# Time-mix and channel-mix token block followed by routed and shared experts

A Trainium2 kernel in raw Bass, and a series of changes to it. Each change is traced through the code, then its result is given.

The kernel takes 2048 tokens of width 512 through five stages, working in four blocks of 512 tokens up to stage 3. Stages 1 and 2 do the time and channel mixing and store the normalised rows `h` into the DRAM scratch `h_d`; stage 3 runs the shared expert, builds the routing tables and stores each token's expert shares beside its `h` row. Stage 4 walks up to 96 slot tiles of 128 rows, 12 to a pass: Pool gathers rows of `h_d` into a ring of six `xg` tiles, TensorE, ScalarE and VectorE run the owning expert, and Pool adds the scaled rows into `res_d` and `shx_d`. Stage 5 adds those two tensors and stores the output. Buffers sit at fixed SBUF offsets and are reused between stages, and hand-counted semaphores, some started with a credit, order all engines and DMAs.

## The inputs

The reference program's inputs, by name, type and shape:

~~~text
L0_attn_x: float32 [1, 2048, 512]
L0_attn_ln1_g: float32 [512]
L0_attn_ln1_b: float32 [512]
L0_attn_ln2_g: float32 [512]
L0_attn_ln2_b: float32 [512]
L0_attn_tm_g: float32 [512]
L0_attn_tm_b: float32 [512]
L0_attn_time_decay: float32 [512]
L0_attn_time_first: float32 [512]
L0_attn_Wk: float32 [512, 512]
L0_attn_Wv: float32 [512, 512]
L0_attn_Wr: float32 [512, 512]
L0_attn_Wo: float32 [512, 512]
L0_attn_bo: float32 [512]
L0_attn_cm_g: float32 [512]
L0_attn_cm_b: float32 [512]
L0_attn_Wck: float32 [512, 2048]
L0_attn_Wcv: float32 [2048, 512]
L0_attn_Wcr: float32 [512, 512]
L0_ffn_gate_w: float32 [512, 32]
L0_ffn_e_bias: float32 [32]
L0_ffn_Wu: float32 [32, 512, 256]
L0_ffn_Wd: float32 [32, 256, 512]
L0_ffn_Wsu: float32 [512, 1024]
L0_ffn_Wsd: float32 [1024, 512]
~~~

## The kernel

This version passes the check below. Parts that the changes do not touch are left out, as marked.

~~~python
import concourse.bass as bass
from concourse import mybir
from contextlib import ExitStack
F = mybir.dt.float32
R = mybir.dt.float32r
HALF = mybir.dt.float16
I32 = mybir.dt.int32
U32 = mybir.dt.uint32
ALU = mybir.AluOpType
ACT = mybir.ActivationFunctionType
AX = mybir.AxisListType.X
P = 128
T, H = 2048, 512
NT = T // P
BT = 4
NB = NT // BT
BLK = BT * P
C = H // P
CI = 2048
NCI = CI // P
SI = 1024
NSI = SI // P
E, EI, TOPK, GROUPS = 32, 256, 4, 4
ROUTE_SCALE = 2.5
EPS_OUT, EPS_IN = 1e-5, 1e-12
SLOT_TILES = T * TOPK // P + E
GROUP = 12
GROUP_MUL, GROUP_SHIFT = (1 << 17) // GROUP + 1, 17
PACK = 6
OWNER_BITS = 5
assert E == 1 << OWNER_BITS and SLOT_TILES % GROUP == 0 and GROUP % 4 == 0
assert all(n * GROUP_MUL >> GROUP_SHIFT == n // GROUP and n * GROUP_MUL < 1 << 24 for n in range(SLOT_TILES))
KB = 1024
SBUF0 = 16512
class Steps:
    def __init__(self, engine, sem, base=0):
        self.engine, self.sem, self.base, self.k = engine, sem, base, 0
    def do(self, instruction):
        self.k += 1
        instruction.then_inc(self.sem, 1)
        return self.k
    def sync(self, apart=False):
        (wait_apart if apart else type(self.engine).wait_ge)(self.engine, self.sem, self.base + self.k)
def wait_apart(engine, sem, value):
    engine.wait_ge(sem, value)
    engine.nop(nofuse=True)
def program(nc, a, out, scratch):
    ctx = ExitStack()
    sem_names = {}
    def sem(name):
        if name not in sem_names:
            sem_names[name] = ctx.enter_context(nc.semaphore(name))
        return sem_names[name]
    def at(name, shape, dt, kb):
        return nc.alloc_sbuf_tensor_at(name, shape, dt, offset=SBUF0 + int(kb * KB))
    with ctx:
        z_d = scratch("z_d", [T, H])
        wcv_d = scratch("wcv_d", [NCI, P, 2 * H])
        h_d = scratch("h_d", [T, H + E])
        hT_d = scratch("hT_d", [NB, P, 2, C, BLK])
        res_d, shx_d = (scratch(name, [T + 2 * P, H]) for name in ("res_d", "shx_d"))
        z_rows, xp_rows, h_rows = (m.rearrange("(b j p) d -> b p j d", j=BT, p=P) for m in (z_d, res_d[0:T], h_d[:, 0:H]))
        share_rows = h_d[:, H:H + E].rearrange("(n p) e -> p n e", p=P)
        shx_rows = shx_d[0:T].rearrange("(b j p) d -> b p j d", j=BT, p=P)
        spare_rows = [m[T:T + 2 * P].rearrange("(n p) (u d) -> p n u d", p=P, u=2) for m in (res_d, shx_d)]
        ident = at("ident", [P, P], F, 200.5)
        onesq = at("onesq", [P, P], F, 201)
        sbc = at("sbc", [P, H], F, 201.5)
        tf = at("tf", [P, C], F, 203.5)
        omtf = at("omtf", [P, C], F, 203.53125)
        ages = at("ages", [P, NT], F, 203.5625)
        mean0 = at("mean0", [P, NT], F, 203.625)
        rstd0 = at("rstd0", [P, NT], F, 203.6875)
        zrow = at("zrow", [P, H], HALF, 203.75)
        nsc = at("nsc", [P, 16, BT], F, 204.75)
        nsci = at("nsci", [P, 2, BT], I32, 205)
        bns = at("bns", [P, BT, 6], F, 205.0625)
        bna = at("bna", [P, BT, 2], F, 205.1875)
        tri = at("tri", [P, P], F, 205.25)
        wck = [at(f"wck_{s}", [P, C, CI], R, 32 * n) for n, s in enumerate(("hi", "lo"))]
# ... lines 81 to 103 left out
        f2 = at("f2", [P, BT, H], F, 120)
        hb = at("hb", [P, BT, H], F, 128)
        xcT = [at(f"xcT_{s}", [P, C, BLK + 1], R, 136 + 8.0625 * n) for n, s in enumerate(("hi", "lo"))]
        rc = at("rc", [P, BT, H], F, 152.5)
# ... lines 108 to 110 left out
        gw = [at(f"gw_{s}", [P, C, E], R, 180.5 + 0.5 * n) for n, s in enumerate(("hi", "lo"))]
        gwf = at("gwf", [P, C, E], F, 181.5)
        sgT = at("sgT", [E, BLK], F, 182)
        tmp = at("tmp", [P, BT, H], F, 186)
# ... lines 115 to 133 left out
        slot_i = at("slot_i", [P, TOPK, NT], I32, 184.6875)
        share = at("share", [P, NT, E], F, 158.5)
        ends_i = at("ends_i", [P, E], I32, 185.1875)
        owner_i = at("owner_i", [P, SLOT_TILES], I32, 185.3125)
        passes_i = at("passes_i", [P, 2], I32, 185.6875)
        ids = at("ids", [P, SLOT_TILES], I32, 206.0)
        rows_i = at("rows_i", [P, SLOT_TILES], I32, 206.5)
        spare = at("spare", [P, SLOT_TILES], F, 207)
        hot_f = at("hot_f", [P, NT, SLOT_TILES], HALF, 96)
        wu4 = at("wu4", [P, 4, C * EI], F, 120)
        wd4 = at("wd4", [P, 4, EI // P * H], F, 136)
        XRING, YRING = 6, 4
        xg = [at(f"xg{n}", [P, H + E], F, 2.125 * n + (96 if n < 3 else 64)) for n in range(XRING)]
        xT4 = at("xT4", [P, 2, C * P], F, 0)
        a4 = at("a4", [P, 2, EI], F, 8)
        aT4 = at("aT4", [P, 2, 2, EI], R, 10)
        yo = at("yo", [P, YRING, H], F, 14)
        wds = at("wds", [P, 2, 2, EI // P * H], R, 34)
        idc = at("idc", [P, GROUP + 4], I32, 103.5)
        idy = at("idy", [P, GROUP], I32, 103.625)
        last = [at(f"last{n}", [P, 8, NT // 8 * H], F, kb) for n, kb in enumerate((104, 64))]
        bank = [ctx.enter_context(nc.psum_tensor(f"bank{i}", [P, 512], F)) for i in range(8)]
        block = ctx.enter_context(nc.Block())
        RSQRT_STEPS = 3 + 9
        def rsqrt(dve, st, v, y):
            half, t = nsci[:, 0], nsc[:, 15]
            st.do(nc.vector.tensor_scalar(half, v.bitcast(I32), 1, None, ALU.logical_shift_right))
            st.sync()
            st.do(nc.vector.tensor_scalar(nsci[:, 1], half, -1.0, float(0x5F3759DF), ALU.mult, ALU.add))
            st.sync()
            st.do(nc.vector.tensor_copy(y, nsci[:, 1].bitcast(F)))
            for _ in range(3):
                st.sync()
                st.do(nc.vector.scalar_tensor_tensor(out=t, in0=y, scalar=-0.5, in1=y, op0=ALU.mult, op1=ALU.mult))
                st.sync()
                st.do(nc.vector.tensor_tensor(t, t, v, ALU.mult))
                st.sync()
                st.do(nc.vector.scalar_tensor_tensor(out=y, in0=t, scalar=1.5, in1=y, op0=ALU.add, op1=ALU.mult))
            st.sync()
        STATS_STEPS = 2 * BT + 1
        NORM_A = STATS_STEPS + 2 * RSQRT_STEPS + 6
        NORM_B = STATS_STEPS + RSQRT_STEPS + 3 * BT - 1
        S1 = NORM_A + NORM_B
        def stats(dve, st, src, eps):
            for j in range(BT):
                st.do(nc.vector.bn_stats(bns[:, j], src[:, j]))
            st.sync(apart=True)
            for j in range(BT):
                st.do(nc.vector.bn_aggr(bna[:, j], bns[:, j]))
            st.sync()
            st.do(nc.vector.tensor_scalar(nsc[:, 1], bna[:, :, 1], eps, None, ALU.add))
            st.sync()
        def dve_norms_a(dve, b):
            st = Steps(dve, sem("s1_dve"), b * S1)
            dve.wait_ge(sem("x_in"), 16 * b + 16)
            stats(dve, st, xb, EPS_OUT)
            rsqrt(dve, st, nsc[:, 1], nsc[:, 2])
            mean_b, rstd_b = mean0[:, bass.ds(b * BT, BT)], rstd0[:, bass.ds(b * BT, BT)]
            st.do(nc.vector.tensor_scalar(mean_b, bna[:, :, 0], 1.0, None, ALU.mult))
            st.do(nc.vector.tensor_scalar(rstd_b, nsc[:, 2], 1.0, None, ALU.mult))
            st.do(nc.vector.tensor_tensor(nsc[:, 3], nsc[:, 2], nsc[:, 2], ALU.mult))
            st.sync()
            st.do(nc.vector.tensor_tensor(nsc[:, 3], nsc[:, 3], bna[:, :, 1], ALU.mult))
            st.sync()
            st.do(nc.vector.tensor_scalar(nsc[:, 3], nsc[:, 3], EPS_IN, None, ALU.add))
            st.sync()
            rsqrt(dve, st, nsc[:, 3], nsc[:, 4])
            st.do(nc.vector.tensor_tensor(nsc[:, 4], nsc[:, 4], nsc[:, 2], ALU.mult))
            st.sync()
            assert st.k == NORM_A, (st.k, NORM_A)
        def dve_norms_b(dve, b):
            st = Steps(dve, sem("s1_dve"), b * S1 + NORM_A)
            for j in range(BT):
                i = nc.vector.scalar_tensor_tensor(out=x1[:, j], in0=xb[:, j], scalar=bna[:, j, 0:1],
                                                   in1=g1b[:, 0], op0=ALU.subtract, op1=ALU.mult)
                i.then_inc(sem("x_free"), 1) if j == BT - 1 else st.do(i)
            dve.wait_ge(sem("x_free"), b + 2)
            for j in range(BT):
# ... lines 212 to 276 left out
        def act_decay(act, b):
            wait_apart(act, sem("m_done"), b + 1)
            for j in range(BT):
                nc.scalar.activation(dec[:, j], tdb[:], ACT.Exp,
                                     scale=ages[:, bass.ds(b * BT + j, 1)]).then_inc(sem("dec_in"), 1)
        def act_wck(act, b):
            wait_apart(act, sem("raw_in"), 32 * b + 32)
            nc.scalar.activation(wck[0][:, bass.ds(b, 1)].rearrange("p a n -> p (a n)"), raw[:],
                                 ACT.Copy).then_inc(sem("whi"), 1)
# ... lines 286 to 343 left out
        def pe_block1(pe, b, last=False):
# ... lines 345 to 352 left out
            for j in range(BT):
                pe.wait_ge(sem("dec_in"), b * BT + j + 1)
                for c in range(C):
                    i = nc.tensor.matmul(bank[c][:], xln[:, j, c * P:(c + 1) * P], dec[:, j], start=False,
                                         stop=last and j == BT - 1)
            i.then_inc(sem("m_fin" if last else "m_done"), 1)
            pe.wait_ge(sem("wlo"), 1)
            pe.wait_ge(sem("mixlo_in"), b * C + C + 4)
# ... lines 361 to 391 left out
        def split_product(dst, lhs, rhs, n):
            parts = [(0, 0), (0, 1), (1, 0)]
            for c in range(n):
                for k, (l, r) in enumerate(parts):
                    i = nc.tensor.matmul(dst, lhs(l, c), rhs(r, c), start=c == 0 and k == 0,
                                         stop=c == n - 1 and k == 2)
            return i
        def vec(name):
            return a[name].partition_broadcast(P)
        x_rows = a["L0_attn_x"][0].rearrange("(b j p) d -> b p j d", j=BT, p=P)
        wck_rows = a["L0_attn_Wck"].rearrange("(c p) n -> c p n", p=P)
        wcv_rows = a["L0_attn_Wcv"].rearrange("(g c p) n -> g p c n", c=C, p=P)
        def square(name):
            return a[name].rearrange("(c p) n -> p c n", p=P)
        def stage1_sync(sp):
            sp.dma_start(xb[:], x_rows[0]).then_inc(sem("x_in"), 16)
            for n, v in enumerate(("ln1_g", "ln1_b", "tm_g", "tm_b")):
                sp.dma_start(g1b[:, n], vec(f"L0_attn_{v}")).then_inc(sem("par_in"), 16)
            sp.dma_start(tdb[:], vec("L0_attn_time_decay")).then_inc(sem("par_in"), 16)
            sp.dma_start(bob[:], vec("L0_attn_bo")).then_inc(sem("par_in"), 16)
            sp.dma_start(tf[:], a["L0_attn_time_first"].rearrange("(c p) -> p c", p=P),
                         allow_slow_non_contiguous=True).then_inc(sem("par_in"), 16)
            sp.dma_start(raw[:].rearrange("p (c n) -> p c n", c=C), square("L0_attn_Wr")).then_inc(sem("raw_in"), 16)
            for name, credit in (("x_free", 1), ("xt_free", 1), ("xt_in", 2), ("z_free", 2), ("zo_st0", 16),
                                 ("zo_st1", 16), ("wst", 16)):
                sp.sem_inc(sem(name), credit)
            sp.wait_ge(sem("wlo"), 1)
            sp.dma_start(raw[:], wck_rows[0]).then_inc(sem("raw_in"), 16)
            sync_tokens(sp, 1)
            with sp.Fori(0, NB - 2) as b:
                sync_block1(sp, b, tokens=True)
            sync_block1(sp, NB - 2)
            sync_block1(sp, NB - 1, last=True)
        def sync_tokens(sp, b):
            wait_apart(sp, sem("x_free"), b + 1)
            sp.dma_start(xb[:], x_rows[bass.ds(b, 1)].rearrange("a p j d -> p (a j) d")).then_inc(sem("x_in"), 16)
# ... lines 428 to 446 left out
        def store_wcv(sp, b):
            sp.dma_start(wcv_d[bass.ds(b * C, C)].rearrange("c p m -> p c m"),
                         stage[:].bitcast(F).rearrange("p c s n -> p c (s n)")).then_inc(sem("wst"), 16)
        def sync_squares(sp):
            sp.wait_ge(sem("xln_in"), NB * BT)
            sp.dma_start(wv[:], square("L0_attn_Wv")).then_inc(sem("wv_in"), 16)
            sp.wait_ge(sem("dec_in"), NB * BT)
            sp.dma_start(wo[:], square("L0_attn_Wo")).then_inc(sem("wo_in"), 16)
        def sync_ahead(sp):
            sp.wait_ge(sem("m_fin"), 1)
            sp.dma_start(f1[:, 0], x_rows[0]).then_inc(sem("x2_in"), 16)
            sp.wait_ge(sem("xt_free"), NB + 1)
            sp.wait_ge(sem("zo_st0"), 32 + 16)
            sp.wait_ge(sem("zo_st1"), 32 + 16)
            sp.dma_start(f2[:], z_rows[0]).then_inc(sem("zl_in"), 16)
            sp.dma_start(raw[:].rearrange("p (c n) -> p c n", c=C), square("L0_attn_Wcr")).then_inc(sem("raw_in"), 16)
            for n, v in enumerate(("ln2_g", "ln2_b", "cm_g", "cm_b")):
                sp.dma_start(g2b[:, n], vec(f"L0_attn_{v}")).then_inc(sem("par2_in"), 16)
            sp.wait_ge(sem("x2_in"), 16)
            sp.dma_start(f1[:, 1], x_rows[1]).then_inc(sem("x2_in"), 16)
        TH_AT = 3
        FRONT, TAIL = 4 * BT + 2 * (STATS_STEPS + RSQRT_STEPS) + 3 * BT, STATS_STEPS + RSQRT_STEPS
        def xx(b, j):
            return f1[:, bass.ds(b & 1, 1), j].rearrange("p a d -> p (a d)")
        def dve_front_x(dve, b):
            st = Steps(dve, sem("front_dve"), b * FRONT)
            wait_apart(dve, sem("x2_in"), 16 * b + 16)
            if not isinstance(b, int):
                wait_apart(dve, sem("ht_st"), 16 * C * (b - 1) + 16)
                wait_apart(dve, sem("lg_in"), b - 1)
            for j in range(BT):
                st.do(nc.vector.tensor_scalar(tmp[:, j], xx(b, j), mean0[:, bass.ds(b * BT + j, 1)],
                                              rstd0[:, bass.ds(b * BT + j, 1)], ALU.subtract, ALU.mult))
            return st
        def dve_front(dve, b, st=None):
            if st is None:
# ... lines 483 to 490 left out
            for j in range(BT):
                st.do(nc.vector.tensor_tensor(xx(b, j), xx(b, j), f2[:, j], ALU.add))
            for n in (0, 2):
                stats(dve, st, f2, EPS_IN)
                rsqrt(dve, st, nsc[:, 1], nsc[:, 2])
                for j in range(BT):
                    st.do(nc.vector.scalar_tensor_tensor(out=f2[:, j], in0=f2[:, j], scalar=bna[:, j, 0:1],
                                                         in1=g2b[:, n], op0=ALU.subtract, op1=ALU.mult))
                st.sync()
                for j in range(BT):
                    i = nc.vector.scalar_tensor_tensor(out=f2[:, j], in0=f2[:, j], scalar=nsc[:, 2, j:j + 1],
                                                       in1=g2b[:, n + 1], op0=ALU.mult, op1=ALU.add)
                    st.do(i) if n == 0 else i.then_inc(sem("xc_in"), 1)
                if n == 0:
                    st.sync()
            dve.wait_ge(sem("xc_in"), b * BT + BT)
            assert st.k == FRONT, (st.k, FRONT)
        def dve_lo_xc(dve, b):
            for c in range(C):
                dve.wait_ge(sem("hiT_in"), b * C + c + 1)
                nc.vector.tensor_tensor(xcT[1][:, c, 1:BLK + 1], bank[6 + c % 2][:], xcT[0][:, c, 1:BLK + 1],
                                        ALU.subtract).then_inc(sem("loT_in"), 1)
        def dve_tail_a(dve, b):
            dve.wait_ge(sem("vc_done"), 2 + NCI * (b + 1))
            dve.wait_ge(sem("h_st"), 16 * b + 16)
            for j in range(BT):
                nc.vector.tensor_tensor(hb[:, j], rc[:, j], bank[j][:], ALU.mult).then_inc(sem("u_in"), 1)
        def dve_tail_b(dve, b):
            st = Steps(dve, sem("tail_dve"), b * TAIL)
            dve.wait_ge(sem("u_in"), 4 + b * BT + BT)
            for j in range(BT):
                nc.vector.tensor_tensor(xx(b, j), xx(b, j), hb[:, j], ALU.add).then_inc(sem("xp_in"), 1)
            wait_apart(dve, sem("xp_in"), b * BT + BT)
            stats(dve, st, f1[:, bass.ds(b & 1, 1)].rearrange("p a j d -> p (a j) d"), EPS_OUT)
            rsqrt(dve, st, nsc[:, 1], nsc[:, 2])
            for j in range(BT):
                nc.vector.tensor_scalar(hb[:, j], xx(b, j), bna[:, j, 0:1], nsc[:, 2, j:j + 1],
                                        ALU.subtract, ALU.mult).then_inc(sem("h_in"), 1)
            dve.wait_ge(sem("h_in"), b * BT + BT)
            assert st.k == TAIL, (st.k, TAIL)
        def dve_lo_h(dve, b):
            for c in range(C):
                dve.wait_ge(sem("hiTH_in"), b * C + c + 1)
                nc.vector.tensor_tensor(hT[c][:, 1], bank[6 + c % 2][:], hT[c][:, 0],
                                        ALU.subtract).then_inc(sem("loTH_in"), 1)
        def stage2_vector(dve, front):
            dve.wait_ge(sem("par2_in"), 16 * 4)
            dve_front(dve, 0, front)
            dve.wait_ge(sem("z_in"), NB * BT)
# ... lines 540 to 542 left out
            dve.wait_ge(sem("gwhi"), 1)
            nc.vector.tensor_tensor(gw[1][:], gwf[:], gw[0][:], ALU.subtract).then_inc(sem("gwlo"), 1)
            dve_front(dve, 1)
            with dve.Fori(1, NB - 1) as b:
# ... lines 547 to 560 left out
        def act_receptance(act, b):
            act.wait_ge(sem("zl_in"), 16 * b + 16)
            for j in range(BT):
                nc.scalar.activation(f2[:, j], f2[:, j], ACT.Sigmoid).then_inc(sem("zs_in"), 1)
        def act_hi_xc(act, b, first=False):
            act.wait_ge(sem("trT_in"), b * C + 1)
            if first:
                act.wait_ge(sem("carry2"), 2)
            else:
                for s in range(2):
                    nc.scalar.activation(xcT[s][:, :, 0:1], xcT[s][:, :, BLK:BLK + 1], ACT.Copy).then_inc(sem("carry2"), 1)
# ... lines 572 to 575 left out
        def act_rc(act, b):
            act.wait_ge(sem("u_in"), b * BT + 4)
            for j in range(BT):
                act.wait_ge(sem("rcp_in"), b * BT + j + 1)
                nc.scalar.activation(rc[:, j], bank[6 + j % 2][:], ACT.Sigmoid).then_inc(sem("rc_in"), 1)
        def act_inner(act, n, i, router=None):
            act.wait_ge(sem("kc_in"), n + 1)
            act.wait_ge(sem("klo_in"), n + 1)
            nc.scalar.activation(ra[:, i % 2], bank[4 + i % 2][:], ACT.Relu).then_inc(sem("kc_free"), 1)
            act.wait_ge(sem("kc_free"), n + 3)
            nc.scalar.activation(ra[:, i % 2], ra[:, i % 2], ACT.Square).then_inc(sem("sq"), 1)
# ... lines 587 to 591 left out
        def act_hi_h(act, b, c):
            act.wait_ge(sem("trH_in"), b * C + c + 1)
            act.wait_ge(sem("ht_st"), 16 * C * b + 16)
            nc.scalar.activation(hT[c][:, 0], bank[6 + c % 2][:], ACT.Copy).then_inc(sem("hiTH_in"), 1)
# ... lines 596 to 619 left out
        def stage2_scalar(act):
            act.wait_ge(sem("gwf_in"), 16)
            nc.scalar.activation(gw[0][:], gwf[:], ACT.Copy).then_inc(sem("gwhi"), 1)
            act_block2(act, 0, first=True)
            with act.Fori(1, NB - 1) as b:
                act_block2(act, b)
            act_block2(act, NB - 1, last=True)
        def pool_inner(pool, n, i):
            pool.wait_ge(sem("khi_in"), n + 1)
            nc.gpsimd.tensor_tensor(ksp[1][:, i % 2], ra[:, i % 2], ksp[0][:, i % 2],
                                    ALU.subtract).then_inc(sem("klo_in"), 1)
        def stage2_gpsimd(pool):
            with pool.Fori(0, NB) as b:
                for i in range(NCI):
                    pool_inner(pool, b * NCI + i, i)
        def pe_inner_up(pe, n, i, weights, rhs):
            pe.wait_ge(sem("kc_free"), n + 1)
            split_product(bank[4 + i % 2][:], lambda s, c: weights[s][:, c, i * P:(i + 1) * P],
                          rhs, C).then_inc(sem("kc_in"), 1)
# ... lines 639 to 680 left out
        def pe_scores(pe, b):
            wait_apart(pe, sem("sg_in"), b + 1)
            for j in range(BT):
                m = nc.tensor.transpose(bank[6][:, j * E:(j + 1) * E], sgT[:, j * P:(j + 1) * P], ident[0:E, 0:E])
            m.then_inc(sem("tsc_in"), 1)
# ... lines 686 to 701 left out
            def down(i):
                if i == 0:
                    pe.wait_ge(sem("u_in"), b * BT + 4)
                pe.wait_ge(sem(f"vr_in{i % 4}"), 64 * b + 16 * (i // 4) + 16)
                pe_inner_down(pe, b * NCI + i, i, NCI - 1, lambda s: vring[:, i % 4, s * H:(s + 1) * H])
            def up(i):
                pe_inner_up(pe, b * NCI + i, i, wck, lambda s, c: xcT[s][:, c, 0:BLK])
# ... lines 709 to 726 left out
        def sp_tail2(sp, b):
# ... lines 728 to 730 left out
            wait_apart(sp, sem("h_in"), b * BT + BT)
            sp.dma_start(h_rows[bass.ds(b, 1)].rearrange("a p j d -> p (a j) d"), hb[:]).then_inc(sem("h_st"), 16)
        def sp_hT(sp, b):
            for c in range(C):
                wait_apart(sp, sem("loTH_in"), 8 + b * C + c + 1)
                sp.dma_start(hT_rows[bass.ds(b, 1), c].rearrange("a p s t -> p (a s) t"),
                             hT[c][:].bitcast(F)).then_inc(sem("ht_st"), 16)
# ... lines 738 to 759 left out
        def stage2_sync(sp):
            for name, credit in (("u_in", 4), ("h_st", 16), ("kc_free", 2), ("klo_in", 2), ("vc_done", 2),
                                 ("loTH_in", 8), ("ht_st", 16),
                                 ("bs_st", 16), ("xt4", 2), ("u4", 2), ("r4", 2), ("at4", 2), ("al4", 2),
                                 ("d4", 2), ("y4", 2)):
                sp.sem_inc(sem(name), credit)
            sp.wait_ge(sem("cst"), 5)
            for n in range(2):
                for u in range(2):
                    for rows in spare_rows:
                        sp.dma_start(rows[:, n, u], zrow[:].bitcast(F)).then_inc(sem("spare_st"), 16)
            sp.wait_ge(sem("wlo"), 2 * NB + 2)
            sp.dma_start(gwf[:], square("L0_ffn_gate_w")).then_inc(sem("gwf_in"), 16)
            sp.wait_ge(sem("zo_st0"), 32 * NB + 16)
            sp.wait_ge(sem("zo_st1"), 32 * NB + 16)
            sp.wait_ge(sem("sbc_in"), 1)
            sp.wait_ge(sem("wst"), 16 * NB + 16)
            sp_block2(sp, 0, first=True)
            with sp.Fori(1, NB - 1) as b:
                sp_block2(sp, b)
            sp_block2(sp, NB - 1, last=True)
        N3 = NB * NCI
        BETWEEN_AT = 2
        def pe_block3(pe, b, router=False, between=None):
            pe.wait_ge(sem("hb_in"), 16 * b + 16)
            def down(i):
                if i == 0:
                    if b == 0:
                        pe.wait_ge(sem("u_in"), NB * BT + 4)
                    else:
                        pe.wait_ge(sem("sh_in"), b * BT)
                pe.wait_ge(sem(f"wsd_lo{i // 4}"), i % 4 // 2 + 1)
                pe_inner_down(pe, N3 + b * NSI + i, i, NSI - 1, lambda s: wsd[s][:, i])
            rhs = lambda s, c: hTb[:, bass.ds(b & 1, 1), s, c].rearrange("p a t -> p (a t)")
            def up(i):
                pe.wait_ge(sem(f"wsu_lo{i // 4}"), i % 4 // 2 + 1)
                pe_inner_up(pe, N3 + b * NSI + i, i, wsu, rhs)
# ... lines 797 to 802 left out
        def pe_counts(pe):
            pe.wait_ge(sem("sel_in"), 1)
            sel = big[3][:].rearrange("p n e -> p (n e)")
            nc.tensor.matmul(bank[6][:], tri[:], sel, start=True, stop=True)
            nc.tensor.matmul(bank[7][:], onesq[:], sel, start=True, stop=True).then_inc(sem("cnt_in"), 1)
# ... lines 808 to 814 left out
        def stage3_tensor(pe):
            pe_block3(pe, 0, router=True)
            pe_block3(pe, 1, between=pe_counts)
            pe_block3(pe, 2, between=lambda pe: pe_ids(pe, (0, 1)))
            pe_block3(pe, 3, between=lambda pe: pe_ids(pe, (2, 3)))
        ORDER3 = (("u", 0), ("u", 1), ("d", 0), ("d", 1), ("u", 2), ("d", 2), ("u", 3), ("d", 3))
        def part3(m, which, k):
            if which == "u":
                return wsu[m][:, :, 2 * k * P:2 * (k + 1) * P], raw3[k % 2][:, 0].rearrange("p (c n) -> p c n", c=C)
            return wsd[m][:, 2 * k:2 * k + 2], raw3[k % 2][:, 1].rearrange("p (c n) -> p c n", c=2)
        def act_hi3(act, *parts):
            for which, k in parts:
                act.wait_ge(sem(f"raw3_in{k % 2}"), 32 * (k // 2) + 32)
                act.wait_ge(sem("kc_in"), N3)
                dst, src = part3(0, which, k)
                nc.scalar.activation(dst, src, ACT.Copy).then_inc(sem("w3hi"), 1)
        def lo3(engine, ops, *parts):
            for which, k in parts:
                engine.wait_ge(sem("w3hi"), ORDER3.index((which, k)) + 1)
                hi, src = part3(0, which, k)
                ops.tensor_tensor(part3(1, which, k)[0], src, hi, ALU.subtract).then_inc(sem(f"ws{which}_lo{k // 2}"), 1)
        def act_block3(act, b, router=False):
            for i in range(NSI):
                act_inner(act, N3 + b * NSI + i, i, NB - 1 if router else None)
                if router and i < 3:
                    act_hi3(act, *((("u", 2),), (("d", 2), ("u", 3)), (("d", 3),))[i])
# ... lines 841 to 848 left out
        def stage3_scalar(act):
            act_hi3(act, *ORDER3[:4])
            act_block3(act, 0, router=True)
            with act.Fori(1, NB) as b:
                act_block3(act, b)
# ... lines 854 to 872 left out
            if last:
                first_gathers(pool)
        def stage3_gpsimd(pool):
            pool_block3(pool, 0, first=True)
            with pool.Fori(1, NB - 1) as b:
                pool_block3(pool, b)
            pool_block3(pool, NB - 1, last=True)
        def sp_raw3(sp, k):
            if k >= 2:
                sp.wait_ge(sem("wsu_lo0"), k - 1)
                sp.wait_ge(sem("wsd_lo0"), k - 1)
            sp.dma_start(raw3[k % 2][:, 0].rearrange("p (c n) -> p c n", c=C),
                         square("L0_ffn_Wsu")[:, :, 2 * k * P:2 * (k + 1) * P]).then_inc(sem(f"raw3_in{k % 2}"), 16)
            sp.dma_start(raw3[k % 2][:, 1].rearrange("p (c n) -> p c n", c=2),
                         square("L0_ffn_Wsd")[:, 2 * k:2 * k + 2]).then_inc(sem(f"raw3_in{k % 2}"), 16)
        def sp_hTb(sp, b):
            sp.dma_start(hTb[:, b % 2].bitcast(F), hT_d[b]).then_inc(sem("hb_in"), 16)
        wu_rows = a["L0_ffn_Wu"].rearrange("e (c p) i -> e p c i", p=P)
        wd_rows = a["L0_ffn_Wd"].rearrange("e (c p) i -> e p c i", p=P)
        def load(sp, e, s):
            sp.dma_start(wu4[:, s].rearrange("p (c n) -> p c n", c=C),
                         wu_rows[bass.ds(e, 1)].rearrange("a p c i -> p (a c) i")).then_inc(sem(f"w4_in{s}"), 16)
            sp.dma_start(wd4[:, s].rearrange("p (c n) -> p c n", n=H),
                         wd_rows[bass.ds(e, 1)].rearrange("a p c i -> p (a c) i")).then_inc(sem(f"w4_in{s}"), 16)
        def landed(sp, r, s):
            wait_apart(sp, sem(f"w4_in{s}"), 32 * r + 32)
            sp.sem_inc(sem("win"), 1)
        def first_experts(sp):
            sp.wait_ge(sem("wsu_lo1"), 2)
            sp.wait_ge(sem("wsd_lo1"), 2)
            sp.wait_ge(sem("lg_in"), NB)
            for s in range(4):
                load(sp, s, s)
        def stage3_sync(sp):
# ... lines 907 to 921 left out
            for b in range(NB):
                if b + 2 < NB:
                    sp.wait_ge(sem("kc_in"), N3 + (b + 1) * NSI)
                    sp.wait_ge(sem("hb_in"), 16 * (b + 2))
                    if b + 2 == NB - 1:
                        sp.wait_ge(sem("ht_st"), 16 * C * NB + 16)
                    sp_hTb(sp, b + 2)
                if b == 1:
                    first_experts(sp)
                if b == 1:
                    sp.wait_ge(sem("share_in"), 1)
                    sp.wait_ge(sem("h_st"), 16 * NB + 16)
                    sp.dma_start(share_rows, share[:]).then_inc(sem("share_st"), 16)
                if b == 2:
                    for s in range(3):
                        landed(sp, 0, s)
                sp.wait_ge(sem("sh_in"), (b + 1) * BT)
                sp.dma_start(shx_rows[b], so[:]).then_inc(sem("bs_st"), 16)
        def routing_vector(dve):
            st = Steps(dve, sem("route"))
            v = nc.vector
            def run(instruction):
                st.do(instruction)
                st.sync()
            tt = lambda o, x, y, op: run(v.tensor_tensor(o, x, y, op))
# ... lines 947 to 1002 left out
            tt(wa, wa, per_tile(den), ALU.mult)
            v.tensor_scalar(share[:], wa, ROUTE_SCALE, None, ALU.mult).then_inc(sem("share_in"), 1)
            run(v.tensor_tensor_scan(flat(wb), ones_row, flat(sel), 0.0, ALU.mult, ALU.add))
            tt(wb, wb, per_tile(four[:]), ALU.subtract)
# ... lines 1007 to 1080 left out
        def passes_of(engine):
            return engine.value_load(passes_i[0:1, 0:1], min_val=E // GROUP - 1, max_val=PASSES - 1)
        PASSES = SLOT_TILES // GROUP
# ... lines 1084 to 1096 left out
        def x_count(i, t):
            return 16 * (GROUP // XRING) * i + 16 * (t // XRING) + 16
        def first_owners(engine, n):
            return [e for _, e in owners(engine, 0, n)]
        def slot_of(ring, e):
            return ring[:, bass.ds(e & 3, 1)].rearrange("p a n -> p (a n)")
        def stage4_tensor(pe):
            def tin(i, t, u):
                s = t % XRING
                pe.wait_ge(sem(f"xg_in{s}"), x_count(i, t))
                pe.wait_ge(sem("xt4"), GROUP * i + t + 1)
                for c in range(C):
                    m = nc.tensor.transpose(bank[u][:, c * P:(c + 1) * P], xg[s][:, c * P:(c + 1) * P], ident[:])
                m.then_inc(sem("t4"), 1)
            def up(g, u, e):
                pe.wait_ge(sem("win"), e + 1)
                pe.wait_ge(sem("xt4"), g + 3)
                pe.wait_ge(sem("r4"), g + 1)
                for c in range(C):
                    m = nc.tensor.matmul(bank[2 + u][:, 0:EI], xT4[:, u, c * P:(c + 1) * P],
                                         slot_of(wu4[:, :, c * EI:(c + 1) * EI], e), start=c == 0, stop=c == C - 1)
                m.then_inc(sem("u4"), 1)
            def turn(g, u):
                pe.wait_ge(sem("s4"), g + 1)
                pe.wait_ge(sem("al4"), g + 1)
                for c in range(EI // P):
                    m = nc.tensor.transpose(bank[4 + u][:, c * P:(c + 1) * P], a4[:, u, c * P:(c + 1) * P], ident[:])
                m.then_inc(sem("at4"), 1)
            def down(g, u):
# ... lines 1126 to 1128 left out
                split_product(bank[6 + u][:], lambda s, c: aT4[:, u, s, c * P:(c + 1) * P],
                              lambda s, c: wds[:, u, s, c * H:(c + 1) * H], EI // P).then_inc(sem("d4"), 1)
            def step(i, t, u, e):
                g = GROUP * i + t
# ... lines 1133 to 1151 left out
            up(last, 1, e)
            down(last - 1, 0)
            turn(last, 1)
            down(last, 1)
        def stage4_scalar(act):
            def x_in(g, u):
                act.wait_ge(sem("t4"), g + 1)
                act.wait_ge(sem("u4"), g + 1)
                nc.scalar.activation(xT4[:, u], bank[u][:], ACT.Copy).then_inc(sem("xt4"), 1)
            def relu(g, u):
                act.wait_ge(sem("u4"), g + 3)
                act.wait_ge(sem("at4"), g + 1)
                nc.scalar.activation(a4[:, u], bank[2 + u][:, 0:EI], ACT.Relu).then_inc(sem("r4"), 1)
            def a_hi(g, u):
                act.wait_ge(sem("at4"), g + 3)
                act.wait_ge(sem("d4"), g + 1)
                nc.scalar.activation(aT4[:, u, 0], bank[4 + u][:, 0:EI], ACT.Copy).then_inc(sem("ah4"), 1)
            def w_hi(g, u, e):
                act.wait_ge(sem("d4"), g + 1)
                wait_apart(act, sem("win"), e + 1)
                nc.scalar.activation(wds[:, u, 0], slot_of(wd4, e), ACT.Copy).then_inc(sem("wh4"), 1)
            def take_y(i, t, u, e, first=False):
                g = GROUP * i + t
                act.wait_ge(sem("d4"), g + 3)
                if not first:
                    act.wait_ge(sem(f"y_st{u}"), (g - u) * 8 - 8 * YRING + 16)
                nc.scalar.activation(yo[:, t % YRING], bank[6 + u][:], ACT.Copy,
                                     scale=xg[t % XRING][:, bass.ds(H + e, 1)]).then_inc(sem("y4"), 1)
            def step(i, t, before, e, more=True, first=False):
                g, u = GROUP * i + t, t % 2
# ... lines 1182 to 1205 left out
        def stage4_vector(dve):
            def square4(g, u):
                dve.wait_ge(sem("r4"), g + 3)
                nc.vector.tensor_tensor(a4[:, u], a4[:, u], a4[:, u], ALU.mult).then_inc(sem("s4"), 1)
            def a_lo(g, u):
                dve.wait_ge(sem("ah4"), g + 1)
                nc.vector.tensor_tensor(aT4[:, u, 1], bank[4 + u][:, 0:EI], aT4[:, u, 0],
                                        ALU.subtract).then_inc(sem("al4"), 1)
            def w_lo(g, u, e):
                dve.wait_ge(sem("wh4"), g + 1)
                nc.vector.tensor_tensor(wds[:, u, 1], slot_of(wd4, e), wds[:, u, 0], ALU.subtract).then_inc(sem("wl4"), 1)
            def step(g, u, e):
                a_lo(g - 1, 1 - u)
                square4(g, u)
                w_lo(g, u, e)
            dve.wait_ge(sem("owner_in"), 1)
            passes = passes_of(dve)
            w_lo(0, 0, first_owners(dve, 1)[0])
            square4(0, 0)
            with dve.Fori(0, PASSES - 1) as i, dve.If(i < passes):
                for k, e in owners(dve, GROUP * i + 1):
                    step(GROUP * i + 1 + k, (1 + k) % 2, e)
            rest = GROUP * passes
            last = rest + GROUP - 1
            for k, e in owners(dve, rest + 1, GROUP - 1):
                step(rest + 1 + k, (1 + k) % 2, e)
            a_lo(last, 1)
        HALF_PASS = GROUP // 2
        def gather(pool, t, col):
            pool.indirect_dma_start(out=xg[t % XRING][:], out_offset=None, in_=h_d,
                                    in_offset=bass.IndirectOffsetOnAxis(ap=idc[:, col:col + 1].bitcast(U32), axis=0)
                                    ).then_inc(sem(f"xg_in{t % XRING}"), 16)
        def first_gathers(pool):
            pool.wait_ge(sem("ids_in"), 1)
            nc.gpsimd.tensor_copy(idc[:, GROUP:GROUP + 4], ids[:, 0:4]).then_inc(sem("idc_in"), 1)
            nc.gpsimd.tensor_copy(idc[:, 0:HALF_PASS], ids[:, 4:4 + HALF_PASS]).then_inc(sem("idc_in"), 1)
            wait_apart(pool, sem("idc_in"), 2)
            pool.wait_ge(sem("h_st"), 16 * NB + 16)
            pool.wait_ge(sem("share_st"), 16)
            gather(pool, 0, GROUP)
            gather(pool, 1, GROUP + 1)
        def stage4_gpsimd(pool):
            def add_rows(i, k):
                g = GROUP * i + k
                wait_apart(pool, sem("y4"), g + 3)
                u = k % 2
                if not isinstance(g, int) or g > 1:
                    wait_apart(pool, sem(f"y_st{u}"), (g - u) * 8)
                pool.indirect_dma_start(out=(res_d, shx_d)[u], out_offset=bass.IndirectOffsetOnAxis(ap=idy[:, k:k + 1].bitcast(U32), axis=0),
                                        in_=yo[:, k % YRING], in_offset=None, compute_op=ALU.add).then_inc(sem(f"y_st{u}"), 16)
            def fetch(i, k):
                wait_apart(pool, sem("y4"), GROUP * i + k + 4 - XRING + 3)
                gather(pool, k + 4, k)
            def slab(tile, of, name, at, n, first, counted):
                nc.gpsimd.tensor_copy(tile[:, at:at + n], of[:, bass.ds(first, n)]).then_inc(sem(name), 1)
                wait_apart(pool, sem(name), counted)
            def second_half(i, n):
                for s in range(XRING):
                    wait_apart(pool, sem(f"xg_in{s}"), x_count(i, s))
                slab(idc, ids, "idc_in", HALF_PASS, n, GROUP * i + 4 + HALF_PASS, 2 * i + 3)
                slab(idy, rows_i, "idy_in", HALF_PASS, HALF_PASS, GROUP * i + HALF_PASS, 2 * i + 2)
            def next_first_half(i):
                for t in range(4, 4 + HALF_PASS):
                    wait_apart(pool, sem(f"xg_in{t % XRING}"), x_count(i, t))
                slab(idc, ids, "idc_in", 0, HALF_PASS, GROUP * i + GROUP + 4, 2 * i + 4)
                slab(idy, rows_i, "idy_in", 0, HALF_PASS, GROUP * i + GROUP, 2 * i + 3)
            def whole_pass(i):
                for k in range(GROUP):
                    if k == HALF_PASS - 1:
                        second_half(i, HALF_PASS)
                    if k == HALF_PASS + 2:
                        next_first_half(i)
                    fetch(i, k)
                    add_rows(i, k)
            pool.wait_ge(sem("owner_in"), 1)
            pool.wait_ge(sem("rows_in"), 1)
            passes = passes_of(pool)
            slab(idy, rows_i, "idy_in", 0, HALF_PASS, 0, 1)
            pool.wait_ge(sem("vc_done"), 2 + N4)
            gather(pool, 2, GROUP + 2)
            gather(pool, 3, GROUP + 3)
            pool.wait_ge(sem("spare_st"), 16 * 8)
            pool.wait_ge(sem("bs_st"), 16 * NB + 16)
            pool.wait_ge(sem("xp_st"), 16 * NB)
            whole_pass(0)
            with pool.Fori(1, PASSES - 1) as i, pool.If(i < passes):
                whole_pass(i)
            for k in range(GROUP):
                if k == HALF_PASS - 1:
                    second_half(passes, HALF_PASS - 4)
                if k < GROUP - 4:
                    fetch(passes, k)
                add_rows(passes, k)
        def stage4_sync(sp):
            sp.wait_ge(sem("owner_in"), 1)
            with sp.Fori(1, E // 4) as r:
                for s in range(4):
                    end = sp.value_load(ends_i[0:1, bass.ds(4 * r + s - 4, 1)], min_val=1, max_val=SLOT_TILES)
                    wait_apart(sp, sem("d4"), end + 2)
                    load(sp, 4 * r + s, s)
                    landed(sp, r if s else r - 1, (s - 1) % 4)
            landed(sp, E // 4 - 1, 3)
        PARTS = 8
# ... lines 1309 to 1316 left out
        def stage5_vector(dve):
            for n in range(PARTS):
                dve.wait_ge(sem(f"last_in{n}"), 32)
                nc.vector.tensor_tensor(last[0][:, n], last[0][:, n], last[1][:, n], ALU.add).then_inc(sem("o5"), 1)
        def stage5_scalar(act):
            for n in range(PARTS):
                act.wait_ge(sem("o5"), n + 1)
                act.dma_start(part_rows(out[0])[:, n], last[0][:, n]).then_inc(sem("o_st"), 16)
            act.wait_ge(sem("o_st"), 16 * PARTS)
# ... lines 1326 to 1333 left out
        def _(pool):
            stage1_gpsimd(pool)
            stage2_gpsimd(pool)
            stage3_gpsimd(pool)
            stage4_gpsimd(pool)
# ... lines 1339 to 1353 left out
        def _(pe):
            stage1_tensor(pe)
            stage2_tensor(pe)
            stage3_tensor(pe)
            stage4_tensor(pe)
def kernel(**inputs):
# ... lines 1360 to 1365 left out
    for name, value in inputs.items():
        v = _np.ascontiguousarray(value)
        arrays[f"in_{name}"] = v
        args[name] = nc.dram_tensor(f"in_{name}", v.shape, _mybir.dt.from_np(v.dtype), kind="ExternalInput").ap()
    out = nc.dram_tensor("out", (1, T, H), _mybir.dt.float32, kind="ExternalOutput").ap()
    program(nc, args, out, lambda name, shape: nc.dram_tensor(name, shape, F).ap())
# ... lines 1372 to 1374 left out
~~~

## The check

Each version is built for the chip and then run in the instruction-level simulator with its race detector on. The run must end, and the outputs must be finite and agree with the reference within bounds. A version can fail by a data race (a PSUM bank conflict among them), a semaphore race, a deadlock, NaN or inf, wrong values, a read of memory that it has not written, or a refusal by the build. The simulator fills memory that was never written with NaN and refuses most reads of bytes that still belong to an earlier tile.

## Change 1, to the kernel above

~~~diff
--- before.py
+++ after.py
@@ -56,11 +56,11 @@
     with ctx:
         z_d = scratch("z_d", [T, H])
         wcv_d = scratch("wcv_d", [NCI, P, 2 * H])
-        h_d = scratch("h_d", [T, H + E])
+        h_d = scratch("h_d", [T, H + 2 * E])
         hT_d = scratch("hT_d", [NB, P, 2, C, BLK])
         res_d, shx_d = (scratch(name, [T + 2 * P, H]) for name in ("res_d", "shx_d"))
         z_rows, xp_rows, h_rows = (m.rearrange("(b j p) d -> b p j d", j=BT, p=P) for m in (z_d, res_d[0:T], h_d[:, 0:H]))
-        share_rows = h_d[:, H:H + E].rearrange("(n p) e -> p n e", p=P)
+        share_rows = h_d[:, H:H + 2 * E].rearrange("(n p) (u e) -> p n u e", p=P, u=2)
         shx_rows = shx_d[0:T].rearrange("(b j p) d -> b p j d", j=BT, p=P)
         spare_rows = [m[T:T + 2 * P].rearrange("(n p) (u d) -> p n u d", p=P, u=2) for m in (res_d, shx_d)]
         ident = at("ident", [P, P], F, 200.5)
@@ -143,7 +143,7 @@
         wu4 = at("wu4", [P, 4, C * EI], F, 120)
         wd4 = at("wd4", [P, 4, EI // P * H], F, 136)
         XRING, YRING = 6, 4
-        xg = [at(f"xg{n}", [P, H + E], F, 2.125 * n + (96 if n < 3 else 64)) for n in range(XRING)]
+        xg = [at(f"xg{n}", [P, H + 2 * E], F, 2.25 * n + (96 if n < 3 else 64)) for n in range(XRING)]
         xT4 = at("xT4", [P, 2, C * P], F, 0)
         a4 = at("a4", [P, 2, EI], F, 8)
         aT4 = at("aT4", [P, 2, 2, EI], R, 10)
@@ -403,6 +403,8 @@
         wcv_rows = a["L0_attn_Wcv"].rearrange("(g c p) n -> g p c n", c=C, p=P)
         def square(name):
             return a[name].rearrange("(c p) n -> p c n", p=P)
+        def spread(name):
+            return a[name].rearrange("(p c) n -> p c n", p=P)
         def stage1_sync(sp):
             sp.dma_start(xb[:], x_rows[0]).then_inc(sem("x_in"), 16)
             for n, v in enumerate(("ln1_g", "ln1_b", "tm_g", "tm_b")):
@@ -466,6 +468,8 @@
             sp.dma_start(f1[:, 1], x_rows[1]).then_inc(sem("x2_in"), 16)
         TH_AT = 3
         FRONT, TAIL = 4 * BT + 2 * (STATS_STEPS + RSQRT_STEPS) + 3 * BT, STATS_STEPS + RSQRT_STEPS
+        def interleaved(m):
+            return m.rearrange("p (q c) -> p c q", c=C)
         def xx(b, j):
             return f1[:, bass.ds(b & 1, 1), j].rearrange("p a d -> p (a d)")
         def dve_front_x(dve, b):
@@ -524,7 +528,7 @@
             stats(dve, st, f1[:, bass.ds(b & 1, 1)].rearrange("p a j d -> p (a j) d"), EPS_OUT)
             rsqrt(dve, st, nsc[:, 1], nsc[:, 2])
             for j in range(BT):
-                nc.vector.tensor_scalar(hb[:, j], xx(b, j), bna[:, j, 0:1], nsc[:, 2, j:j + 1],
+                nc.vector.tensor_scalar(hb[:, j].rearrange("p (c q) -> p c q", c=C), interleaved(xx(b, j)), bna[:, j, 0:1], nsc[:, 2, j:j + 1],
                                         ALU.subtract, ALU.mult).then_inc(sem("h_in"), 1)
             dve.wait_ge(sem("h_in"), b * BT + BT)
             assert st.k == TAIL, (st.k, TAIL)
@@ -769,7 +773,7 @@
                     for rows in spare_rows:
                         sp.dma_start(rows[:, n, u], zrow[:].bitcast(F)).then_inc(sem("spare_st"), 16)
             sp.wait_ge(sem("wlo"), 2 * NB + 2)
-            sp.dma_start(gwf[:], square("L0_ffn_gate_w")).then_inc(sem("gwf_in"), 16)
+            sp.dma_start(gwf[:], spread("L0_ffn_gate_w")).then_inc(sem("gwf_in"), 16)
             sp.wait_ge(sem("zo_st0"), 32 * NB + 16)
             sp.wait_ge(sem("zo_st1"), 32 * NB + 16)
             sp.wait_ge(sem("sbc_in"), 1)
@@ -882,13 +886,13 @@
                 sp.wait_ge(sem("wsu_lo0"), k - 1)
                 sp.wait_ge(sem("wsd_lo0"), k - 1)
             sp.dma_start(raw3[k % 2][:, 0].rearrange("p (c n) -> p c n", c=C),
-                         square("L0_ffn_Wsu")[:, :, 2 * k * P:2 * (k + 1) * P]).then_inc(sem(f"raw3_in{k % 2}"), 16)
+                         spread("L0_ffn_Wsu")[:, :, 2 * k * P:2 * (k + 1) * P]).then_inc(sem(f"raw3_in{k % 2}"), 16)
             sp.dma_start(raw3[k % 2][:, 1].rearrange("p (c n) -> p c n", c=2),
                          square("L0_ffn_Wsd")[:, 2 * k:2 * k + 2]).then_inc(sem(f"raw3_in{k % 2}"), 16)
         def sp_hTb(sp, b):
             sp.dma_start(hTb[:, b % 2].bitcast(F), hT_d[b]).then_inc(sem("hb_in"), 16)
-        wu_rows = a["L0_ffn_Wu"].rearrange("e (c p) i -> e p c i", p=P)
-        wd_rows = a["L0_ffn_Wd"].rearrange("e (c p) i -> e p c i", p=P)
+        wu_rows = a["L0_ffn_Wu"].rearrange("e (p c) i -> e p c i", p=P)
+        wd_rows = a["L0_ffn_Wd"].rearrange("e (p c) i -> e p c i", p=P)
         def load(sp, e, s):
             sp.dma_start(wu4[:, s].rearrange("p (c n) -> p c n", c=C),
                          wu_rows[bass.ds(e, 1)].rearrange("a p c i -> p (a c) i")).then_inc(sem(f"w4_in{s}"), 16)
@@ -931,7 +935,8 @@
                 if b == 1:
                     sp.wait_ge(sem("share_in"), 1)
                     sp.wait_ge(sem("h_st"), 16 * NB + 16)
-                    sp.dma_start(share_rows, share[:]).then_inc(sem("share_st"), 16)
+                    for u in range(2):
+                        sp.dma_start(share_rows[:, :, u], share[:]).then_inc(sem("share_st"), 16)
                 if b == 2:
                     for s in range(3):
                         landed(sp, 0, s)
@@ -1161,7 +1166,8 @@
             def relu(g, u):
                 act.wait_ge(sem("u4"), g + 3)
                 act.wait_ge(sem("at4"), g + 1)
-                nc.scalar.activation(a4[:, u], bank[2 + u][:, 0:EI], ACT.Relu).then_inc(sem("r4"), 1)
+                nc.scalar.activation(a4[:, u].rearrange("t (c p) -> t c p", p=P),
+                                     bank[2 + u][:, 0:EI].rearrange("t (p c) -> t c p", p=P), ACT.Relu).then_inc(sem("r4"), 1)
             def a_hi(g, u):
                 act.wait_ge(sem("at4"), g + 3)
                 act.wait_ge(sem("d4"), g + 1)
@@ -1241,7 +1247,7 @@
             nc.gpsimd.tensor_copy(idc[:, 0:HALF_PASS], ids[:, 4:4 + HALF_PASS]).then_inc(sem("idc_in"), 1)
             wait_apart(pool, sem("idc_in"), 2)
             pool.wait_ge(sem("h_st"), 16 * NB + 16)
-            pool.wait_ge(sem("share_st"), 16)
+            pool.wait_ge(sem("share_st"), 32)
             gather(pool, 0, GROUP)
             gather(pool, 1, GROUP + 1)
         def stage4_gpsimd(pool):
~~~

The change stores `h` with its columns interleaved, loads weights through `spread` or equivalent views, reorders `relu`'s output, and stores `share` twice in wider `h_d` rows. Two things are to be checked: whether each contraction over `hb` or `a4` meets weight rows in the same order, and whether all columns of `h_d` that `gather` reads are written once `share_st` reaches 32.

`dve_tail_b` fills column 128c + q of `hb[:, j]` from column 4q + c of `xx(b, j)`. `spread` puts weight row 4p + c on partition p of chunk c, and `gwf`, the `Wsu` half of `raw3` and `wu_rows` all split their 512 rows so. `tin` transposes gathered rows in chunks of 128, so partition p of chunk c carries feature 4p + c and meets row 4p + c. `relu` writes `a4` column 128c + p from bank column 2p + c; `turn` transposes by 128, and `wd_rows`, splitting 256 rows, supplies row 2p + c. `Wsd` keeps `square`, and the columns of `Wsu` are sliced without reordering. The transpose of `hb` into `hT` is left out, but the kernel above is right with `square`, so it too goes by chunks of 128, and the gate and the shared expert also pair equal indices.

`h_rows` writes columns 0 to 511 of `h_d`; the two stores of `share` write 512 to 543 and 544 to 575. Each adds 16 to `share_st`, so 32 needs both full counts, which the Trainium skill (DMA: Bandwidth & Descriptors) gives as the sign that data has landed. `h_st` at 80 is the credit of 16 plus four block stores. All 576 gathered columns are written, and the 2.25 KB tiles end at 102.75 and 77.5, below `idc`.

Verdict: it passes the check.

Result: the version passed the check.

## Change 2, on top of change 1

~~~diff
--- before.py
+++ after.py
@@ -60,7 +60,7 @@
         hT_d = scratch("hT_d", [NB, P, 2, C, BLK])
         res_d, shx_d = (scratch(name, [T + 2 * P, H]) for name in ("res_d", "shx_d"))
         z_rows, xp_rows, h_rows = (m.rearrange("(b j p) d -> b p j d", j=BT, p=P) for m in (z_d, res_d[0:T], h_d[:, 0:H]))
-        share_rows = h_d[:, H:H + 2 * E].rearrange("(n p) (u e) -> p n u e", p=P, u=2)
+        share_rows = h_d[:, H:H + E].rearrange("(n p) e -> p n e", p=P)
         shx_rows = shx_d[0:T].rearrange("(b j p) d -> b p j d", j=BT, p=P)
         spare_rows = [m[T:T + 2 * P].rearrange("(n p) (u d) -> p n u d", p=P, u=2) for m in (res_d, shx_d)]
         ident = at("ident", [P, P], F, 200.5)
@@ -143,7 +143,7 @@
         wu4 = at("wu4", [P, 4, C * EI], F, 120)
         wd4 = at("wd4", [P, 4, EI // P * H], F, 136)
         XRING, YRING = 6, 4
-        xg = [at(f"xg{n}", [P, H + 2 * E], F, 2.25 * n + (96 if n < 3 else 64)) for n in range(XRING)]
+        xg = [at(f"xg{n}", [P, H + E], F, 2.125 * n + (96 if n < 3 else 64)) for n in range(XRING)]
         xT4 = at("xT4", [P, 2, C * P], F, 0)
         a4 = at("a4", [P, 2, EI], F, 8)
         aT4 = at("aT4", [P, 2, 2, EI], R, 10)
@@ -935,8 +935,7 @@
                 if b == 1:
                     sp.wait_ge(sem("share_in"), 1)
                     sp.wait_ge(sem("h_st"), 16 * NB + 16)
-                    for u in range(2):
-                        sp.dma_start(share_rows[:, :, u], share[:]).then_inc(sem("share_st"), 16)
+                    sp.dma_start(share_rows, share[:]).then_inc(sem("share_st"), 16)
                 if b == 2:
                     for s in range(3):
                         landed(sp, 0, s)
@@ -1247,7 +1246,7 @@
             nc.gpsimd.tensor_copy(idc[:, 0:HALF_PASS], ids[:, 4:4 + HALF_PASS]).then_inc(sem("idc_in"), 1)
             wait_apart(pool, sem("idc_in"), 2)
             pool.wait_ge(sem("h_st"), 16 * NB + 16)
-            pool.wait_ge(sem("share_st"), 32)
+            pool.wait_ge(sem("share_st"), 16)
             gather(pool, 0, GROUP)
             gather(pool, 1, GROUP + 1)
         def stage4_gpsimd(pool):
~~~

The change returns `share_rows`, the `xg` tiles and the `share_st` count to the single-share form, while `h_d` keeps `H + 2 * E` columns. Two things are to be checked: whether `gather`, with `in_=h_d`, steps by the full row of `h_d` yet reads only written columns that fit `xg`, and whether `share_st` at 16 covers every store of `share` that the gathers need.

`in_=h_d` hands over the whole table, 2048 contiguous rows of 576 floats, so index n selects the element at n × 576. That table does not set the amount moved: it has 2048 rows, while `idc[:, col:col + 1]` brings 128 indices. The destination `xg[t % XRING][:]` sets it, 544 floats per partition. Each run therefore covers columns 0 to 543. The store through `h_rows` writes 0 to 511 and the store through `share_rows` writes 512 to 543; columns 544 to 575 are neither written nor moved. A run is 2176 bytes, the 2.125 KB spacing, so it ends where the next tile starts. `take_y` reads `H + e`, up to 543.

`sp.dma_start(share_rows, share[:])` is now a single store of `[P, NT, E]` that adds 16. With one store on `share_st`, the count of 16 is that store's full completion. Pool waits for it, and for `h_st` at 80, before `gather(pool, 0, GROUP)`; the gathers of `stage4_gpsimd` come later in the same Pool program. Columns 0 to 511 keep the interleaved order that the `(p c)` weight views expect.

Verdict: it passes the check.

Result: the version passed the check.

## Change 3, on top of change 1

~~~diff
--- before.py
+++ after.py
@@ -528,7 +528,7 @@
             stats(dve, st, f1[:, bass.ds(b & 1, 1)].rearrange("p a j d -> p (a j) d"), EPS_OUT)
             rsqrt(dve, st, nsc[:, 1], nsc[:, 2])
             for j in range(BT):
-                nc.vector.tensor_scalar(hb[:, j].rearrange("p (c q) -> p c q", c=C), interleaved(xx(b, j)), bna[:, j, 0:1], nsc[:, 2, j:j + 1],
+                nc.vector.tensor_scalar(hb[:, j], xx(b, j), bna[:, j, 0:1], nsc[:, 2, j:j + 1],
                                         ALU.subtract, ALU.mult).then_inc(sem("h_in"), 1)
             dve.wait_ge(sem("h_in"), b * BT + BT)
             assert st.k == TAIL, (st.k, TAIL)
~~~

The change makes `dve_tail_b` write `hb[:, j]` from `xx(b, j)` in plain column order, without the `interleaved` view. Two things are to be checked: whether the column order of `hb` matches the row order in which `gwf`, `raw3` and `wu4` are loaded, and whether the order of `a4` that `relu` writes still matches the rows of `wd4`.

`dve_tail_b` now puts feature 128c + p into column 128c + p of `hb[:, j]`. The weights are still loaded by the `(p c)` split: `spread("L0_ffn_gate_w")`, `spread("L0_ffn_Wsu")` and `wu_rows` place row 4p + c on partition p of chunk c. A contraction therefore multiplies feature 128c + p by row 4p + c. The two agree only where 3p = 127c, at c = 0, p = 0 and at c = 3, p = 127, so features 0 and 511 are paired correctly and the other 510 are not. Feature 1, for one, meets row 4. On the expert path `h_rows` stores this `hb`, `gather` copies it and `tin` transposes it in chunks of 128 against `wu4`.

`relu` still writes `a4` column 128c + p from bank column 2p + c, and `wd_rows` supplies row 2p + c, so that product is paired correctly. Its input is already a wrong sum.

The gate logits and the shared expert are computed from the same mismatch. `add_rows` and the store to `shx_rows[b]` carry finite, wrong numbers into `res_d` and `shx_d`, and stage 5 adds them into the output. No wait is touched, so the fault is purely in the values.

Verdict: it gives wrong values.

Result: the version gave wrong values.

~~~text
output 0 (1, 2048, 512): relative error 1.071e+00 (under 2e-2 is asked for); farthest at (0, 1864, 181): 25.556785583496094 for -45.76837921142578
~~~
